# A change to a kernel

A Trainium2 kernel in raw Bass. Each change is traced through the code before it is run; then its result is given, and at the end why.

## The inputs

The reference program's inputs, by name, type and shape:

~~~text
L0_attn_x: float32 [8, 512, 128]
L0_attn_Wq: float32 [128, 128]
L0_attn_bq: float32 [128]
L0_attn_Wk: float32 [128, 128]
L0_attn_bk: float32 [128]
L0_attn_Wv: float32 [128, 128]
L0_attn_bv: float32 [128]
L0_attn_gamma: float32 [128]
L0_attn_beta: float32 [128]
L0_ffn_ln_scale: float32 [128]
L0_ffn_ln_bias: float32 [128]
L0_ffn_attn_w: float32 [128, 128]
L0_ffn_attn_b: float32 [128]
L0_ffn_gate_w: float32 [8, 128]
L0_ffn_w1: float32 [8, 128, 512]
L0_ffn_b1: float32 [8, 512]
L0_ffn_w2: float32 [8, 512, 128]
L0_ffn_b2: float32 [8, 128]
L0_ffn_next_w: float32 [128, 128]
L0_ffn_next_b: float32 [128]
~~~

## The kernel

This version passes the check below. Parts that the changes do not touch are left out, as marked.

~~~python
from contextlib import ExitStack
import concourse.bass as bass
from concourse import mybir
F32 = mybir.dt.float32
BF16 = mybir.dt.bfloat16
I32 = mybir.dt.int32
ALU = mybir.AluOpType
ACT = mybir.ActivationFunctionType
AX = mybir.AxisListType
P = 128
B, T, C = 8, 512, 128
HEADS, DH = 16, 8
E, HID = 8, 512
MB = 2
NT = B * T // P
TB = T // P
STEPS = B // MB
MT = NT // MB
LOADS = ((0, 2 * TB), (2 * TB, 2 * TB), (4 * TB, NT - 4 * TB))
GROUPS = ((0, 4 * TB), (4 * TB, 2 * TB), (6 * TB, 2 * TB))
FIRST = {t0 // TB: k for k, (t0, n) in enumerate(GROUPS)}
EC = T // 2
HC = HID // P
G = 4
NG = HEADS // G
PARTS = 3
VW = DH + 1
SPLIT = PARTS * PARTS * DH
MROW = SPLIT
LIVE = MROW + 1 + PARTS
BLOCK = 3
BAR_ROWS = 48
STACK = LIVE + BAR_ROWS
assert BAR_ROWS * BLOCK >= P and STACK <= P
QROWS = PARTS * DH + 1 + PARTS
BAR_KEYS = (0.0, 2.0 ** -37, 2.0 ** 13, 2.0 ** 63)
BAR_QUERIES = (-2.0 ** 62, -2.0 ** 12, -2.0 ** -38)
STORES = (PARTS + 1, 2 * PARTS - 1)
# ... lines 39 to 44 stand in the diff
TOP12 = -4096
class Tokens:
    def __init__(self, eng):
        self.eng, self.counts = eng, {}
    def next(self, sem, n=1):
        key = id(sem)
        count = self.counts.get(key, (sem, 0))[1] + n
        self.counts[key] = (sem, count)
        return count
    def settle(self):
        for sem, count in self.counts.values():
            self.eng.sem_inc(sem, -count)
        self.counts = {}
def rsqrt_newton(link, dve, y, t, a, steps):
    link(dve.tensor_scalar(t.bitcast(I32), a.bitcast(I32), 1, None, ALU.logical_shift_right))
    link(dve.tensor_scalar(y.bitcast(I32), t.bitcast(I32), -1, RSQRT_SEED, ALU.mult, ALU.add))
    for _ in range(steps):
        link(dve.tensor_tensor(t, y, y, ALU.mult))
        link(dve.tensor_tensor(t, t, a, ALU.mult))
        link(dve.tensor_scalar(t, t, -0.5, 1.5, ALU.mult, ALU.add))
        link(dve.tensor_tensor(y, y, t, ALU.mult))
def row_sum(link, dve, total, s16, s8, s4, s2, src):
    add = dve.tensor_tensor
    link(dve.tensor_reduce(s16, src.rearrange("p n (k l) -> p n l k", l=16), AX.X, ALU.add))
    v = s16.rearrange("p n (a b l) -> p n a b l", a=2, b=2)
    link(add(s8, v[:, :, :, 0, :], v[:, :, :, 1, :], ALU.add))
    link(add(s4, s8[:, :, 0, :], s8[:, :, 1, :], ALU.add))
    v = s4.rearrange("p n (a b) -> p n a b", b=2)
    link(add(s2, v[:, :, :, 0], v[:, :, :, 1], ALU.add))
    link(add(total, s2[:, :, 0], s2[:, :, 1], ALU.add))
# ... lines 75 to 77 left out
def build_program(nc, ctx, x, wq, wk, wv, wattn, wnext, w1, w2, cols, rows, out):
    def sb(name, shape, dt=F32, where=ctx):
        return where.enter_context(nc.sbuf_tensor(name, shape, dt))
    def sem(name):
        return ctx.enter_context(nc.semaphore(name))
# ... lines 83 to 86 left out
    mask_dram = nc.dram_tensor("mask_scratch", (NT, P), BF16, kind="Internal").ap()
    x_all = sb("x_all", [P, NT, C])
    xn_all = sb("xn_all", [P, NT, C])
    gate_all = sb("gate_all", [P, NT, C])
    v_all = sb("v_all", [P, NT, HEADS * VW])
    zero_all = sb("zero_all", [P, NT])
    live_all = sb("live_all", [P, NT])
    ones_b = sb("ones_b", [PARTS, T], BF16)
    ident = sb("ident", [P, P])
    ident_b = sb("ident_b", [P, P], BF16)
    bar_q = sb("bar_q", [BAR_ROWS, T], BF16)
    bar_k = sb("bar_k", [BAR_ROWS, T], BF16)
# ... lines 99 to 104 stand in the diff
    w1_sb = w1_room[:, :].rearrange("p (e h) -> p e h", e=E)
    w2_sb = w2_room[:, :].rearrange("p (e j d) -> p e j d", e=E, j=HC)
    def stack_of(room):
        return room[:, :].bitcast(BF16).rearrange("p (g h t) -> p g h t", g=NG, h=G)
# ... lines 109 to 115 stand in the diff
        for r in range(PARTS):
            n = QROWS if r == PARTS - 1 else PARTS * DH
            src = q_dram[bass.ds(b, 1), 0:n, G * g:G * g + G, :].rearrange("b r h t -> (b r) (h t)")
            sp.dma_start(qx[par][PARTS * DH * r:PARTS * DH * r + n, g].rearrange("p h t -> p (h t)"),
                         src).then_inc(stack_in[par][g], 16)
    def load_keys(sp, b, par, g):
        for r in range(PARTS):
            src = k_dram[bass.ds(b, 1), r:r + PARTS, :, G * g:G * g + G, :].rearrange("b p d h t -> (b p d) (h t)")
            sp.dma_start(kx[par][PARTS * DH * r:PARTS * DH * (r + 1), g].rearrange("p h t -> p (h t)"),
                         src).then_inc(stack_in[par][g], 16)
    def load_mask(sp, b, par, g, done):
        src = mask_dram[bass.ds(b * TB, TB), :].rearrange("n t -> (n t)")
        sp.dma_start(kx[par][MROW:MROW + 1, g],
                     src.unsqueeze(0).unsqueeze(0).broadcast_to([1, G, T])).then_inc(done, 16)
    def load_fixed(sp, par, g):
        sp.dma_start(kx[par][MROW + 1:LIVE, g],
                     ones_b[:, :].unsqueeze(1).broadcast_to([PARTS, G, T])).then_inc(fixed_in[par][g], 16)
# ... lines 133 to 138 stand in the diff
        def s1(name, shape, dt=F32):
            return sb(name, shape, dt, one)
        wq_sb, wk_sb, wv_sb = s1("wq_sb", [P, C]), s1("wk_sb", [P, C]), s1("wv_sb", [P, C])
        wattn_sb, wnext_sb = s1("wattn_sb", [P, C]), s1("wnext_sb", [P, C])
        cols_sb = s1("cols_sb", [P, cols.shape[1]])
        bq, bk, ln_scale, ln_bias, attn_b = (cols_sb[:, k:k + 1] for k in range(5))
        b2 = [cols_sb[:, 5 + e:6 + e] for e in range(E)]
        b1 = [[cols_sb[:, 5 + E + HC * e + j:6 + E + HC * e + j] for j in range(HC)] for e in range(E)]
        ones_p = s1("ones_p", [P, P], BF16)
        bias_rest = s1("bias_rest", [P, 2, C])
        bias_part = s1("bias_part", [P, PARTS, 2, C], BF16)
        bias_rows = s1("bias_rows", [P, 2, C], BF16)
        s16, s8, s4 = s1("s16", [P, NT, 16]), s1("s8", [P, NT, 2, 4]), s1("s4", [P, NT, 4])
        s2 = s1("s2", [P, NT, 2])
        win = s1("win", [P, NT, 4])
        small = s1("small", [P, 16, NT])
        cen, work = xn_all, gate_all
        quo = s1("quo", [P, TB, C])
        qhi = s1("qhi", [P, TB, C])
        qlo = s1("qlo", [P, TB, C])
        xl_st = s1("xl_st", [P, 2, TB, C])
        shift = s1("shift", [P, NT])
        xnT = s1("xnT", [P, 2, T])
        xlT = s1("xlT", [P, T])
        xaT = s1("xaT", [P, T])
        hid = s1("hid", [P, 2, HC, EC])
        eoT = s1("eoT", [P, T])
# ... lines 166 to 174 stand in the diff
        w_in, w_ffn_in = sem("w_in"), sem("w_ffn_in")
        blank, consts = sem("blank"), sem("consts")
        bars_ready = sem("bars_ready")
        dve_self, act_self = sem("dve_self"), sem("act_self")
        xn_ready, sums_ready = sem("xn_ready"), sem("sums_ready")
# ... lines 180 to 184 left out
        xa_done, h_done, eo_done, next_done = sem("xa_done"), sem("h_done"), sem("eo_done"), sem("next_done")
# ... lines 186 to 193 left out
        mask_ready, maskT_done, maskT_ready, mask_out = (sem(n) for n in (
            "mask_ready", "maskT_done", "maskT_ready", "mask_out"))
        mean, var, a, v2, y, y2, t, t2, s, sh, sl, r, nr, rem, t3 = (small[:, k, :] for k in range(15))
# ... lines 197 to 206 left out
        with nc.Block() as block:
            @block.sync
            def _(sp):
                for k, (t0, n) in enumerate(LOADS):
# ... lines 211 to 221 left out
                tok = Tokens(sp)
                for i in range(B - 1):
# ... lines 224 to 226 left out
                    if i == 1:
                        sp.wait_ge(bars_ready, 1)
                        for g in range(NG):
                            load_fixed(sp, 0, g)
# ... lines 231 to 236 stand in the diff
                pool.memset(ident_b[:, :], 0.0).then_inc(blank, 1)
                pool.memset(ones_p[:, :], 1.0).then_inc(blank, 1)
                pool.memset(ones_b[:, :], 1.0).then_inc(blank, 1)
# ... lines 240 to 248 left out
                pool.sem_inc(consts, 2)
                chain = [0]
                def link(ins):
                    chain[0] += 1
                    ins.then_inc(pool_self, 1)
                    pool.wait_ge(pool_self, chain[0])
# ... lines 255 to 260 left out
                for p in range(PARTS):
                    on_p = slice(32 * p, 32 * p + 1)
                    link(pool.tensor_copy(bias_rows[on_p, :, :], bias_part[on_p, p]))
                pool.sem_inc(bias_ready, 1)
# ... lines 265 to 267 left out
                def bar_rows():
# ... lines 269 to 279 left out
                    pool.sem_inc(bars_ready, 1)
# ... lines 281 to 297 left out
                def first_roots(tok, group):
# ... lines 299 to 317 left out
                    link(tt(s_, s_, t_, ALU.add))
                def root_halves(group):
                    at = slice(group[0], group[0] + group[1])
                    halves(s[:, at], sh[:, at], sl[:, at], t[:, at], t3[:, at])
                    pool.sem_inc(roots_ready, 1)
                def totals(tok, i):
                    at = slice(TB * i, TB * i + TB)
                    pool.wait_ge(lanes_ready, tok.next(lanes_ready))
                    v = s16[:, at, :].rearrange("p n (a b l) -> p n a b l", a=2, b=2)
                    link(tt(s8[:, at, :, :], v[:, :, :, 0, :], v[:, :, :, 1, :], ALU.add))
                    link(tt(s4[:, at, :], s8[:, at, 0, :], s8[:, at, 1, :], ALU.add))
                    v = s4[:, at, :].rearrange("p n (a b) -> p n a b", b=2)
                    link(tt(s2[:, at, :], v[:, :, :, 0], v[:, :, :, 1], ALU.add))
                    link(tt(rem[:, at], s2[:, at, 0], s2[:, at, 1], ALU.add))
                    link(pool.tensor_scalar(shift[:, at], rem[:, at], -1.0 / C, None, ALU.mult))
                    link(tt(shift[:, at], shift[:, at], y2[:, at], ALU.mult))
                    pool.sem_inc(sums_ready, 1)
                tok = Tokens(pool)
                for i in range(B):
# ... lines 337 to 343 left out
                    if i == 5:
                        root_halves(GROUPS[2])
                    if i == 1:
# ... lines 347 to 360 stand in the diff
                chain = [0]
                def link(ins):
                    chain[0] += 1
                    ins.then_inc(dve_self, 1)
                    dve.wait_ge(dve_self, chain[0])
                tt = dve.tensor_tensor
                def means(group):
                    at = slice(group[0], group[0] + group[1])
# ... lines 369 to 371 left out
                def centred(group):
                    t0, n = group
                    at = slice(t0, t0 + n)
                    xg = x_all[:, at, :]
                    link(tt(cen[:, at, :], xg, mean[:, at].unsqueeze(2).broadcast_to([P, n, C]), ALU.subtract))
                def variances(group):
                    at = slice(group[0], group[0] + group[1])
                    link(tt(work[:, at, :], cen[:, at, :], cen[:, at, :], ALU.mult))
                    link(dve.tensor_reduce(win[:, at, :], work[:, at, :].rearrange("p n (w k) -> p n w k", k=32),
                                           AX.X, ALU.add))
                    link(tt(var[:, at], win[:, at, 0], win[:, at, 1], ALU.add))
                    link(tt(var[:, at], var[:, at], win[:, at, 2], ALU.add))
                    link(tt(var[:, at], var[:, at], win[:, at, 3], ALU.add))
                    link(dve.tensor_scalar(a[:, at], var[:, at], 1.0 / C, 1e-5, ALU.mult, ALU.add))
                    link(dve.tensor_scalar(v2[:, at], var[:, at], (1.0 + 1e-5) / C, 1e-5 * 1e-5, ALU.mult, ALU.add))
                def seeds(group):
                    at = slice(group[0], group[0] + group[1])
                    both, bits, first = small[:, 2:4, at], small[:, 6:8, at], small[:, 4:6, at]
                    link(dve.tensor_scalar(bits.bitcast(I32), both.bitcast(I32), 1, None, ALU.logical_shift_right))
                    link(dve.tensor_scalar(first.bitcast(I32), bits.bitcast(I32), -1, RSQRT_SEED, ALU.mult, ALU.add))
                    dve.sem_inc(seeds_ready, 1)
                def roots(group):
# ... lines 394 to 407 left out
                    link(dve.scalar_tensor_tensor(out=rem_, in0=t_, scalar=-2.0, in1=rem_, op0=ALU.mult, op1=ALU.add))
# ... lines 409 to 411 left out
                    link(dve.scalar_tensor_tensor(out=s_, in0=t_, scalar=0.5, in1=s_, op0=ALU.mult, op1=ALU.add))
# ... lines 413 to 416 left out
                    dve.sem_inc(root_done, 1)
                def inverses(tok, group):
                    at = slice(group[0], group[0] + group[1])
# ... lines 420 to 422 left out
                def quotients(i):
                    tiles = slice(TB * i, TB * i + TB)
# ... lines 425 to 428 left out
                    for in0, by, in1, op, dst in (
                            (qhi, sh, cu, ALU.subtract, wu), (qlo, sh, wu, ALU.add, wu),
                            (qhi, sl, wu, ALU.add, wu), (qlo, sl, wu, ALU.add, wu),
                            (wu, nr, quo, ALU.add, xn_all[:, tiles, :])):
# ... lines 433 to 436 left out
                        link(ins)
                    dve.sem_inc(xn_ready, 1)
                def sums(i):
# ... lines 440 to 450 stand in the diff
                    dve.wait_ge(rest_ready, i + 1)
                def lows(tok, i):
                    dve.wait_ge(mid_ready, tok.next(mid_ready))
# ... lines 454 to 461 left out
                tok = Tokens(dve)
# ... lines 463 to 471 left out
                for i in range(B):
# ... lines 473 to 483 left out
                        seeds(GROUPS[2])
                    if i > 0:
                        rests(tok, i - 1)
# ... lines 487 to 495 stand in the diff
                link(dve.tensor_scalar(half[:, :, :], rows_sb[:, 2:4, :], 0.5, None, ALU.mult))
            @block.scalar
            def _(act):
                act.wait_ge(w_in, 16 * 6)
                act.wait_ge(consts, 1)
                act.sem_inc(vb_free, 1)
                for s in range(2):
                    act.sem_inc(parts_out[s][0], 16 * STORES[0])
                    act.sem_inc(parts_out[s][1], 16 * STORES[1])
                def second_norm(tok, i):
                    act.wait_ge(sums_ready, tok.next(sums_ready))
# ... lines 507 to 511 left out
                def norm_out(tok, n):
                    act.wait_ge(trx_done, tok.next(trx_done))
                    act.activation(xnT[:, n % 2, :], banks[:, TRX, :], ACT.Copy).then_inc(xnT_ready, 1)
                def second_out(tok):
                    act.wait_ge(trl_done, tok.next(trl_done))
                    act.activation(xlT[:, :], banks[:, TRL, :], ACT.Identity, bias=ln_bias,
                                   scale=ln_scale).then_inc(xlT_ready, 1)
                def product_out(tok):
                    act.wait_ge(xa_done, tok.next(xa_done))
                    act.activation(xaT[:, :], banks[:, XB, :], ACT.Identity, bias=attn_b).then_inc(xaT_ready, 1)
                def gelu_out(tok, i):
                    act.wait_ge(next_done, tok.next(next_done))
                    act.activation(gate_all[:, TB * i:TB * i + TB, :].rearrange("p n c -> p (n c)"), banks[:, VB, :],
# ... lines 525 to 531 left out
                def split(tok, i, o):
# ... lines 533 to 536 left out
                    act.activation(full[:, o, :], banks[:, QB + o, :], ACT.Relu, bias=bias)
                    act.activation(parts[:, i % 2, o, 0, :], banks[:, QB + o, :], ACT.Relu,
                                   bias=bias).then_inc(split_ready, 1)
                def values_out(tok, i):
                    act.wait_ge(v_done, tok.next(v_done))
                    at = slice(TB * i, TB * i + TB)
                    act.activation(v_all[:, at, :].rearrange("p n (h w) -> p n h w", w=VW)[:, :, :, 0:DH],
                                   banks[:, VB, :].rearrange("p (n h d) -> p n h d", n=TB, d=DH),
                                   ACT.Relu).then_inc(vb_free, 1)
                tok = Tokens(act)
# ... lines 547 to 553 left out
                values_out(tok, 0)
                for i in range(B):
                    n, last = i % STEPS, i == B - 1
                    if i > 0:
# ... lines 558 to 566 stand in the diff
                        for j in range(HC):
                            if j % 2 == 0:
                                act.wait_ge(h_done, tok.next(h_done))
                            ins = act.activation(hid[:, h, j, :],
                                                 banks[:, bank + j // 2, EC * (j % 2):EC * (j % 2) + EC],
                                                 ACT.Gelu, bias=b1[2 * n + h][j])
                        ins.then_inc(hid_ready, 1)
                    if last:
                        mids(tok, i)
                    if not last:
                        second_norm(tok, i + 1)
                    act.wait_ge(eo_done, tok.next(eo_done))
                    for h in range(2):
                        ins = act.activation(eoT[:, EC * h:EC * h + EC], banks[:, XB, EC * h:EC * h + EC],
                                             ACT.Identity, bias=b2[2 * n + h])
                    ins.then_inc(eoT_ready, 1)
                    if not last:
# ... lines 584 to 587 left out
            def _(pe):
                mm = pe.matmul
                pe.wait_ge(w_in, 16 * 6)
                pe.wait_ge(consts, 2)
                def normed(tok, i):
                    pe.wait_ge(xn_ready, tok.next(xn_ready))
                    for k in range(TB):
                        ins = pe.transpose(banks[:, TRX, P * k:P * k + P], xn_all[:, TB * i + k, :], ident[:, :])
                    ins.then_inc(trx_done, 1)
                def second_normed(tok, i):
                    pe.wait_ge(xl_ready, tok.next(xl_ready))
                    for k in range(TB):
                        ins = pe.transpose(banks[:, TRL, P * k:P * k + P], xl_st[:, i % 2, k, :], ident[:, :])
                    ins.then_inc(trl_done, 1)
                def projections(tok, i):
                    xT = xnT[:, i % 2, :]
                    mm(banks[:, QB, :], wq_sb[:, :], xT, start=True, stop=True).then_inc(q_done, 1)
                    mm(banks[:, KB, :], wk_sb[:, :], xT, start=True, stop=True).then_inc(k_done, 1)
                    pe.wait_ge(vb_free, tok.next(vb_free))
                    bias_first(0)
                    for k in range(TB):
                        ins = mm(banks[:, VB, P * k:P * k + P], xT[:, P * k:P * k + P], wv_sb[:, :],
                                 start=False, stop=(k == TB - 1))
                    ins.then_inc(v_done, 1)
                def attn_product(tok, n):
                    pe.wait_ge(xlT_ready, tok.next(xlT_ready))
                    mm(banks[:, XB, :], wattn_sb[:, :], xlT[:, :], start=True, stop=False)
                    if n > 0:
                        pe.wait_ge(xnT_ready, tok.next(xnT_ready))
                    mm(banks[:, XB, :], ident[:, :], xnT[:, n % 2, :], start=False, stop=True).then_inc(xa_done, 1)
                def bias_first(row):
                    return mm(banks[:, VB, :], ones_p[:, :],
                              bias_rows[:, row:row + 1, :].broadcast_to([P, TB, C]), start=True, stop=False)
                def hold(n):
# ... lines 622 to 627 stand in the diff
                    for k in range(TB):
                        ins = mm(banks[:, VB, P * k:P * k + P], eoT[:, P * k:P * k + P], wnext_sb[:, :],
                                 start=False, stop=(k == TB - 1))
                    ins.then_inc(next_done, 1)
                tok = Tokens(pe)
                pe.wait_ge(bias_ready, 1)
                pe.wait_ge(root_done, 1)
                hold(HELD)
# ... lines 636 to 638 left out
                second_normed(tok, 0)
                attn_product(tok, 0)
                for i in range(B):
# ... lines 642 to 651 stand in the diff
                    for h in range(2):
                        bank = H0B if h == 0 else QB
                        if h == 1:
                            pe.wait_ge(vb_free, tok.next(vb_free))
                        for j in range(HC):
                            ins = mm(banks[:, bank + j // 2, EC * (j % 2):EC * (j % 2) + EC],
                                     w1_sb[:, 2 * n + h, P * j:P * j + P], xaT[:, EC * h:EC * h + EC],
# ... lines 659 to 670 stand in the diff
                        normed(tok, i + 1)
# ... lines 672 to 686 stand in the diff
            at = c * T
            for k, heads in parts_of:
                for h in heads:
                    KPLACE[k, h] = at
                    at += T - P * k
# ... lines 692 to 705 stand in the diff
        ots = s2b("ots", [P, T])
        rec = s2b("rec", [P, TB, G, 2])
        att = s2b("att", [P, TB, C])
        res = s2b("res", [P, TB, C])
        seed = s2b("seed", [P, 2, TB])
        newton = s2b("newton", [P, TB])
        mix = s2b("mix", [P, 2, TB, C])
        mixed = s2b("mixed", [P, TB, C])
        gate = s2b("gate", [P, TB, C])
        last_gate = s2b("last_gate", [P, TB, C])
        factors = s2b("factors", [P, 2, TB, C])
        stats = s2b("stats2", [P, TB, 6])
        aggr = s2b("aggr2", [P, TB, 2])
        bits = s2b("bits", [P, TB])
        mrow_in = [sem("mrow_in0"), sem("mrow_in1")]
        s_done, s_free = sem("s_done"), sem("s_free")
        mparts_ready, mt_done, mT_ready = (sem(n) for n in ("mparts_ready", "mt_done", "mT_ready"))
        st_done, exp_done = sem("st_done"), sem("exp_done")
# ... lines 724 to 730 left out
        with nc.Block() as block:
            @block.sync
            def _(sp):
                def maxima(tok, par, g):
                    sp.wait_ge(mT_ready, tok.next(mT_ready))
                    sp.dma_start(qx[par][MROW + 1:LIVE, g].rearrange("p h (n t) -> p (h n) t", t=P),
                                 mT[:, g % 2, :]).then_inc(mrow_in[g % 2], 16)
# ... lines 738 to 741 left out
                def batch(tok, b):
                    par, last = b % 2, b == B - 1
# ... lines 744 to 747 left out
                    for g in range(NG):
                        if g < NG - 1:
                            maxima(tok, par, g + 1)
                        elif not last:
                            maxima(tok, 1 - par, 0)
                        if not last:
# ... lines 754 to 756 left out
                            if b == 1:
                                store_keys(sp, B - 1, range(g, 2 * PARTS - 1, NG))
                        if g == 0 and b >= 2:
                            store(tok, b - 2)
                    if last:
# ... lines 762 to 770 left out
                tok = Tokens(sp)
# ... lines 772 to 774 left out
                maxima(tok, 0, 0)
# ... lines 776 to 778 left out
            def _(pool):
                tt = pool.tensor_tensor
                chain = [0]
                def link(ins):
                    chain[0] += 1
# ... lines 784 to 790 stand in the diff
                    link(tt(mneg[:, 1], mneg[:, 0], part[0], ALU.subtract))
                    link(pool.tensor_copy(part[1], mneg[:, 1]))
                    tt(part[2], mneg[:, 1], part[1], ALU.subtract).then_inc(mparts_ready, 1)
                def values_in(b, g):
                    pool.tensor_copy(vg[:, g, :, :, VW * (g % 2):VW * (g % 2 + 1)],
                                     v_all[:, b * TB:b * TB + TB, G * VW * g:G * VW * (g + 1)].rearrange(
                                         "p n (h w) -> p n h w", w=VW))
                def normalise(tok):
                    var, y = seed[:, 0], seed[:, 1]
                    pool.wait_ge(stats_ready, tok.next(stats_ready))
                    for _ in range(3):
                        link(tt(newton[:, :], y, y, ALU.mult))
                        link(tt(newton[:, :], newton[:, :], var, ALU.mult))
                        link(pool.tensor_scalar(newton[:, :], newton[:, :], -0.5, 1.5, ALU.mult, ALU.add))
# ... lines 805 to 807 left out
                    pool.sem_inc(res_free, 1)
                def gate_in(tok, b):
# ... lines 810 to 812 left out
                    link(tt(into[:, :, :], into[:, :, :], gel, ALU.add))
                def scaled():
                    link(tt(mix[:, 0], mix[:, 1], half[:, 0:1, :].broadcast_to([P, TB, C]), ALU.mult))
                    link(tt(mix[:, 1], mix[:, 0], half[:, 1:2, :].broadcast_to([P, TB, C]), ALU.add))
                def mix_out(b):
                    at = bass.ds(b * TB, TB)
                    link(tt(mix[:, 0], mix[:, 1], gate[:, :, :], ALU.mult))
                    pool.sem_inc(gate_free, 1)
                    if b > 0:
                        pool.wait_ge(out_stored, 16 * b)
                    tt(mixed[:, :, :], mix[:, 0], x_all[:, at, :], ALU.add).then_inc(out_ready, 1)
                def last_factors(tok, b):
                    at = bass.ds(b * TB, TB)
                    link(tt(factors[:, 1], last_gate[:, :, :], half[:, 1:2, :].broadcast_to([P, TB, C]), ALU.mult))
                    link(tt(factors[:, 1], factors[:, 1], x_all[:, at, :], ALU.add))
                    link(tt(factors[:, 0], last_gate[:, :, :], half[:, 0:1, :].broadcast_to([P, TB, C]), ALU.mult))
                    pool.sem_inc(factors_ready, 1)
                def batch(tok, b):
                    first, last = b == 0, b == B - 1
                    for g in range(NG):
                        if not (last and g >= NG - 2):
                            maxima(NG * b + g + 2)
                        if g == 0 and not first:
                            values_in(b, NG - 1)
                        if g > 0 and not last:
# ... lines 838 to 844 left out
                        if last and g == 2:
                            gate_in(tok, b)
                            last_factors(tok, b)
                        if g == 3 and not first:
                            mix_out(b - 1)
# ... lines 850 to 862 stand in the diff
            def _(dve):
                chain = [0]
                def link(ins):
                    chain[0] += 1
                    ins.then_inc(dve_self, 1)
                    dve.wait_ge(dve_self, chain[0])
                tt = dve.tensor_tensor
                slots = [0]
                def chunk(tok, u, c):
                    q, heads = SCHUNKS[c]
                    w = P * (q + 1)
                    dve.wait_ge(s_done, tok.next(s_done))
                    dve.tensor_reduce(mx[:, u % 2, heads[0]:heads[-1] + 1, q],
                                      banks[:, S0 + slots[0] % SLOTS, 0:w * len(heads)].rearrange(
                                          "p (h k) -> p h k", k=w), AX.X, ALU.max).then_inc(s_free, 1)
                    slots[0] += 1
                def attended(tok, pair):
                    dve.wait_ge(otr_done, tok.next(otr_done))
                    v = banks[:, S0 + slots[0] % SLOTS, :].rearrange("p (n j w) -> p n j w", n=TB, j=G)[
                        :, :, :, 0:VP].rearrange("p n j (u w) -> p n j u w", u=2)
                    link(dve.reciprocal(rec[:, :, :, :], v[:, :, :, :, DH]))
                    for u in range(2):
                        at = G * DH * (2 * pair + u)
                        ins = tt(att[:, :, at:at + G * DH].rearrange("p n (j d) -> p n j d", d=DH), v[:, :, :, u, 0:DH],
                                 rec[:, :, :, u].unsqueeze(3).broadcast_to([P, TB, G, DH]), ALU.mult)
                    ins.then_inc(s_free, 1)
                    slots[0] += 1
                def last_rows():
                    link(dve.tensor_scalar(seed[:, 0], aggr[:, :, 1], 1e-8, None, ALU.add))
                    rsqrt_newton(link, dve, seed[:, 1], bits[:, :], seed[:, 0], 3)
                    dve.wait_ge(factors_ready, 2)
                    for k in range(0, TB, 2):
# ... lines 895 to 900 left out
                        tt(mixed[:, two, :], res[:, two, :], factors[:, 1, two, :], ALU.add).then_inc(half_out, 1)
                def batch_stats(tok, b, piece):
                    if piece == 0:
                        dve.wait_ge(res_free, tok.next(res_free))
                        dve.wait_ge(s_free, SLOTS + slots[0])
# ... lines 906 to 919 left out
                    if piece == 3:
                        link(dve.tensor_scalar(seed[:, 0], aggr[:, :, 1], 1e-8, None, ALU.add))
                        rsqrt_newton(link, dve, seed[:, 1], bits[:, :], seed[:, 0], 0)
                        dve.sem_inc(stats_ready, 1)
                def batch(tok, b):
                    first, last = b == 0, b == B - 1
                    for g in range(NG):
                        for c in range(NS):
                            if not (last and g >= NG - 2):
                                chunk(tok, g + 2, c)
# ... lines 930 to 933 left out
                            if not first:
                                for piece, at in enumerate(((0, 9), (1, 3), (1, 6), (1, 9))):
                                    if (g, c) == at:
                                        batch_stats(tok, b - 1, piece)
                    if last:
                        dve.wait_ge(s_free, SLOTS + slots[0])
                        attended(tok, 1)
                        for piece in range(3):
                            batch_stats(tok, b, piece)
                        last_rows()
# ... lines 944 to 952 stand in the diff
            def _(act):
                places = [0]
                def bank():
                    places[0] += 1
                    return ST0 + (places[0] - 1) % RING
                def maxima(tok, u):
                    act.wait_ge(mt_done, tok.next(mt_done))
                    act.activation(mT[:, u % 2, :], banks[:, bank(), :].bitcast(BF16)[0:PARTS * G * TB, 0:P],
                                   ACT.Copy).then_inc(exp_done, 1)
                    act.wait_ge(exp_done, RING + places[0])
                    act.sem_inc(mT_ready, 1)
# ... lines 964 to 968 left out
                def output(tok):
                    act.wait_ge(ot_done, tok.next(ot_done))
                    act.activation(ots[:, :], banks[:, OT, :], ACT.Copy).then_inc(ots_ready, 1)
                def batch(tok, b):
                    first, last = b == 0, b == B - 1
                    for g in range(NG):
                        for j in range(NK):
# ... lines 976 to 980 left out
                            act.activation(pt[:, T * j:T * j + T], banks[:, bank(), :],
# ... lines 982 to 990 left out
                    if last:
                        output(tok)
                act.sem_inc(exp_done, RING)
                act.sem_inc(gate_free, 1)
                tok = Tokens(act)
                maxima(tok, 0)
# ... lines 997 to 999 left out
            def _(pe):
                mm = pe.matmul
                slots, places = [0], [0]
                def slot(tok):
                    pe.wait_ge(s_free, tok.next(s_free))
                    slots[0] += 1
                    return S0 + (slots[0] - 1) % SLOTS
                def place(tok):
                    pe.wait_ge(exp_done, tok.next(exp_done))
                    places[0] += 1
                    return ST0 + (places[0] - 1) % RING
                def chunk(tok, par, u, c):
                    q, heads = SCHUNKS[c]
                    g, w = u % NG, P * (q + 1)
                    by = par if u < NG else 1 - par
                    bank = slot(tok)
                    for i, h in enumerate(heads):
                        o = banks[:, bank, w * i:w * i + w]
                        if q > 0:
                            mm(o[:, 0:w - P], qx[by][0:LIVE, g, h, P * q:P * q + P], kx[by][0:LIVE, g, h, 0:w - P],
                               start=True, stop=True)
# ... lines 1021 to 1026 stand in the diff
                                 ident_b[:, :]).then_inc(mt_done, 1)
                def keys(tok, par, g, j):
                    bank, at = place(tok), 0
                    for k, heads in KCHUNKS[j]:
                        n = T - P * k
                        for h in heads:
                            o = banks[:, bank, at:at + n]
                            if k < TB - 1:
                                mm(o[:, P:n], kx[par][0:LIVE, g, h, P * k:P * k + P],
                                   qx[par][0:LIVE, g, h, P * k + P:T], start=True, stop=True)
                            ins = mm(o[:, 0:P], kx[par][0:STACK, g, h, P * k:P * k + P],
                                     qx[par][0:STACK, g, h, P * k:P * k + P], start=True, stop=True)
                            at += n
                    ins.then_inc(st_done, 1)
                def values(u, part):
                    g = u % NG
                    blocks, behind = part
                    pe.wait_ge(exp_done, shown(u, behind - 1))
                    for k in blocks:
                        n = T - P * k
                        for h in range(G):
                            ins = mm(banks[32 * h:32 * h + VP, OT, P * k:T], vg[:, g, k, h, :],
                                     pt[:, KPLACE[k, h]:KPLACE[k, h] + n], start=(k == 0 and g % 2 == 0),
                                     stop=(k == TB - 1 and g % 2 == 1), skip_group_check=True)
                    ins.then_inc(early_free if part is EARLY else late_free if g % 2 == 0 else ot_done, 1)
                def outputs(tok):
                    bank = slot(tok)
                    pe.wait_ge(ots_ready, tok.next(ots_ready))
                    for k in range(TB):
                        ins = pe.transpose(banks[:, bank, P * k:P * k + P], ots[:, P * k:P * k + P], ident[:, :])
                    ins.then_inc(otr_done, 1)
                def batch(tok, b):
                    par, first, last = b % 2, b == 0, b == B - 1
                    for g in range(NG):
                        u = NG * b + g
                        ahead = u + 2 < UNITS
                        pe.wait_ge(mrow_in[g % 2], tok.next(mrow_in[g % 2], 16))
                        if ahead:
                            if u + 2 < 2 * NG:
                                pe.wait_ge(fixed_in[(u + 2) // NG][(u + 2) % NG], 48)
                            loaded = stack_in[par if g + 2 < NG else 1 - par][(g + 2) % NG]
                            pe.wait_ge(loaded, tok.next(loaded, UNIT_DMAS))
# ... lines 1069 to 1074 left out
                        if ahead:
                            chunk(tok, par, g + 2, 2)
                        keys(tok, par, g, 3)
                        if ahead:
                            chunk(tok, par, g + 2, 3)
                        if u > 0:
                            values(u - 1, LATE)
                        if ahead:
                            chunk(tok, par, g + 2, 4)
                        if u + 1 < UNITS:
                            maxima(tok, g + 1)
                        keys(tok, par, g, 4)
                        if ahead:
                            chunk(tok, par, g + 2, 5)
                        keys(tok, par, g, 5)
                        if ahead:
                            chunk(tok, par, g + 2, 6)
# ... lines 1092 to 1094 left out
                        if ahead:
                            chunk(tok, par, g + 2, 7)
                            chunk(tok, par, g + 2, 8)
                        keys(tok, par, g, 7)
                        if ahead:
                            chunk(tok, par, g + 2, 9)
                        keys(tok, par, g, 8)
                        values(u, EARLY)
                        keys(tok, par, g, 9)
                        if ahead:
                            chunk(tok, par, g + 2, 10)
                    if last:
# ... lines 1107 to 1121 stand in the diff
_ROWS = ["L0_attn_bv", "L0_ffn_next_b", "L0_attn_gamma", "L0_attn_beta"]
def kernel(**inputs):
    import numpy as np
    import concourse.bacc as bacc
    from concourse.bass_utils import run_bass_kernel_spmd
    a = {k: np.asarray(v) for k, v in inputs.items()}
    b1 = a["L0_ffn_b1"].reshape(E * HC, P)
# ... lines 1129 to 1146 left out
~~~

## The check

Each version is built for the chip and then run in the instruction-level simulator with its race detector on. The run must end, and the outputs must be finite and agree with the reference within bounds. A version can fail by a data race, a semaphore race, a deadlock, NaN or inf, wrong values, a read of memory that it has not written, or a refusal by the build. The simulator fills memory that was never written with NaN and refuses most reads of bytes that still belong to an earlier tile.

## Change 1, to the kernel above

~~~diff
--- before.py
+++ after.py
@@ -39,6 +39,8 @@
 BIG = 2.0 ** 100
 HELD = 22
 LATE_ROWS = {2: 6}
+MASKED = (B // 2 + 1, B - 1)
+FIRST_PLACES = ((1, 2, 3, 5, 6, 7), (1, 2, 4, 5, 6))
 IDLE_PRODUCTS = 8
 SCALE = float(DH) ** -0.5
 RSQRT_SEED = 0x5F3759DF
@@ -99,6 +101,7 @@
     q_fixed = sb("q_fixed", [HEADS, 1 + PARTS, T], BF16)
     rows_sb = sb("rows_sb", [P, 4, C])
     half = sb("half", [P, 2, C])
+    mx = sb("mx", [P, 2, G, TB])
     UNIT_DMAS = 16 * (2 * PARTS + 1)
     w1_room, w2_room = sb("w1_room", [P, E * HID]), sb("w2_room", [P, E * HC * C])
     assert NG * G * T == 2 * E * HID == 2 * E * HC * C
@@ -109,7 +112,7 @@
     q_own, k_own = sb("q_own", [P, E * HID]), sb("k_own", [P, E * HID])
     qx, kx = [stack_of(q_own), stack_of(w1_room)], [stack_of(k_own), stack_of(w2_room)]
     stack_in = [[sem(f"stack_in{par}_{g}") for g in range(NG)] for par in range(2)]
-    mask_in = sem("first_mask_in")
+    mask_in = sem("second_mask_out")
     fixed_in = [[sem(f"fixed_in{par}_{g}") for g in range(NG)] for par in range(2)]
     banks = ctx.enter_context(nc.psum_tensor("banks", [P, 8, 512], F32))
     def load_queries(sp, b, par, g):
@@ -133,6 +136,10 @@
         for stack, bar in ((kx[par], bar_k), (qx[par], bar_q)):
             sp.dma_start(stack[LIVE:STACK, g],
                          bar[:, :].unsqueeze(1).broadcast_to([BAR_ROWS, G, T])).then_inc(fixed_in[par][g], 16)
+    SCHUNKS = ([(3, (h,)) for h in range(G)] + [(2, (h,)) for h in range(G)]
+               + [(1, (0, 1)), (1, (2, 3)), (0, tuple(range(G)))])
+    NS = len(SCHUNKS)
+    AHEAD = 2
     SLOTS, RING = 4, 3
     S0, ST0, OT = 0, SLOTS, SLOTS + RING
     with ExitStack() as one:
@@ -166,9 +173,11 @@
         full = s1("full", [P, 2, T])
         rest = s1("rest", [P, 2, T])
         mask_b = s1("mask_b", [P, NT], BF16)
-        maskT = s1("maskT", [NT, P], BF16)
+        maskT = s1("maskT", [NT // 2, 2, P], BF16)
         parts = s1("parts", [P, 2, 2, PARTS, T], BF16)
         TRX, TRL, QB, KB, VB, XB, H0B = range(7)
+        FIRST_BANKS = (TRL, TRX)
+        first_done, first_free = sem("first_done"), sem("first_free")
         x_in = [sem(f"x_in{k}") for k in range(len(LOADS))]
         rows_in, bias_ready = sem("rows_in"), sem("bias_ready")
         pool_self = sem("pool_self")
@@ -231,6 +240,12 @@
                     if 2 <= i < 2 + NG:
                         load_queries(sp, 0, 0, i - 2)
                         load_keys(sp, 0, 0, i - 2)
+                    if i == B // 2:
+                        sp.wait_ge(maskT_ready, 1)
+                        sp.dma_start(mask_dram[0:NT // 2, :], maskT[:, 0]).then_inc(mask_out, 16)
+                        sp.wait_ge(mask_out, 16)
+                        for g in range(NG):
+                            load_mask(sp, 0, 0, g, stack_in[0][g])
             @block.gpsimd
             def _(pool):
                 pool.memset(ident[:, :], 0.0).then_inc(blank, 1)
@@ -347,14 +362,9 @@
                         first_roots(tok, GROUPS[1])
                     if i == 4:
                         first_roots(tok, GROUPS[2])
-                pool.wait_ge(maskT_ready, 1)
-                pool.dma_start(mask_dram, maskT[:, :]).then_inc(mask_out, 16)
-                pool.wait_ge(mask_out, 16)
-                for g in range(NG):
-                    load_mask(pool, 0, 0, g, mask_in)
-                pool.wait_ge(mask_in, 16 * NG)
-                for g in range(NG):
-                    pool.sem_inc(stack_in[0][g], 16)
+                pool.wait_ge(maskT_ready, 2)
+                pool.dma_start(mask_dram[NT // 2:NT, :], maskT[:, 1]).then_inc(mask_in, 16)
+                pool.wait_ge(mask_in, 16)
                 pool.sem_inc(blank, -10)
             @block.vector
             def _(dve):
@@ -440,11 +450,20 @@
                     tiles = slice(TB * i, TB * i + TB)
                     dve.tensor_reduce(s16[:, tiles, :], xn_all[:, tiles, :].rearrange("p n (k l) -> p n l k", l=16),
                                       AX.X, ALU.add).then_inc(lanes_ready, 1)
-                def masks():
-                    dve.wait_ge(sums_ready, B)
-                    link(dve.tensor_scalar(zero_all[:, :], rem[:, :], 0.0, None, ALU.is_equal))
-                    link(dve.tensor_scalar(live_all[:, :], zero_all[:, :], -1.0, 1.0, ALU.mult, ALU.add))
-                    dve.tensor_scalar(mask_b[:, :], zero_all[:, :], -BIG, None, ALU.mult).then_inc(mask_ready, 1)
+                def masks(part):
+                    at = slice(NT // 2 * part, NT // 2 * (part + 1))
+                    dve.wait_ge(sums_ready, B // 2 * (part + 1))
+                    link(dve.tensor_scalar(zero_all[:, at], rem[:, at], 0.0, None, ALU.is_equal))
+                    link(dve.tensor_scalar(live_all[:, at], zero_all[:, at], -1.0, 1.0, ALU.mult, ALU.add))
+                    dve.tensor_scalar(mask_b[:, at], zero_all[:, at], -BIG, None, ALU.mult).then_inc(mask_ready, 1)
+                def first_maxima(tok, u, chunks):
+                    for c in chunks:
+                        q, heads = SCHUNKS[c]
+                        w = P * (q + 1)
+                        dve.wait_ge(first_done, tok.next(first_done))
+                        dve.tensor_reduce(mx[:, u, heads[0]:heads[-1] + 1, q],
+                                          banks[:, FIRST_BANKS[c % 2], 0:w * len(heads)].rearrange(
+                                              "p (h k) -> p h k", k=w), AX.X, ALU.max).then_inc(first_free, 1)
                 def rests(tok, i):
                     dve.wait_ge(split_ready, tok.next(split_ready, 2))
                     tt(rest[:, :, :], full[:, :, :], parts[:, i % 2, :, 0, :], ALU.subtract).then_inc(rest_ready, 1)
@@ -487,9 +506,15 @@
                     if i == 1:
                         dve.wait_ge(x_in[2], 16)
                         statistics(GROUPS[1])
-                masks()
+                    if i == B // 2:
+                        masks(0)
+                masks(1)
+                first_maxima(tok, 0, range(NS))
                 lows(tok, B - 2)
+                first_maxima(tok, 1, range(3))
                 rests(tok, B - 1)
+                first_maxima(tok, 1, range(3, NS))
+                dve.wait_ge(first_free, AHEAD * NS)
                 lows(tok, B - 1)
                 link(dve.memset(banks[:, OT, :], 0.0))
                 dve.wait_ge(rows_in, 16)
@@ -558,9 +583,9 @@
                         split(tok, i, 0)
                         split(tok, i, 1)
                         values_out(tok, i)
-                    if last:
-                        act.wait_ge(maskT_done, 1)
-                        act.activation(maskT[:, :], banks[:, TRX, :].bitcast(BF16)[0:NT, 0:P],
+                    if i in MASKED:
+                        act.wait_ge(maskT_done, tok.next(maskT_done))
+                        act.activation(maskT[:, MASKED.index(i)], banks[:, TRX, :].bitcast(BF16)[0:NT // 2, 0:P],
                                        ACT.Copy).then_inc(maskT_ready, 1)
                     for h in range(2):
                         bank = H0B if h == 0 else QB
@@ -622,6 +647,21 @@
                     for _ in range(n):
                         mm(banks[:, TRX, :], ones_p[:, :], bias_rows[:, 0:1, :].broadcast_to([P, TB, C]),
                            start=True, stop=True)
+                def first_chunk(u, c):
+                    if c == 1:
+                        pe.wait_ge(maskT_ready, u + 1)
+                    if c > 1:
+                        pe.wait_ge(first_free, NS * u + c - 1)
+                    q, heads = SCHUNKS[c]
+                    w = P * (q + 1)
+                    for k, h in enumerate(heads):
+                        o = banks[:, FIRST_BANKS[c % 2], w * k:w * k + w]
+                        if q > 0:
+                            mm(o[:, 0:w - P], qx[0][0:LIVE, u, h, P * q:P * q + P], kx[0][0:LIVE, u, h, 0:w - P],
+                               start=True, stop=True)
+                        ins = mm(o[:, w - P:w], qx[0][0:STACK, u, h, P * q:P * q + P],
+                                 kx[0][0:STACK, u, h, w - P:w], start=True, stop=True)
+                    ins.then_inc(first_done, 1)
                 def next_product():
                     pe.wait_ge(eoT_ready, tok.next(eoT_ready))
                     bias_first(1).then_inc(w2_done, 1)
@@ -642,10 +682,17 @@
                     n = i % STEPS
                     if i > 0:
                         projections(tok, i)
-                    if i == B - 1:
-                        pe.wait_ge(mask_ready, 1)
-                        pe.transpose(banks[:, TRX, :].bitcast(BF16)[0:NT, 0:P], mask_b[:, :],
+                    if i in MASKED:
+                        part = MASKED.index(i)
+                        pe.wait_ge(mask_ready, part + 1)
+                        pe.transpose(banks[:, TRX, :].bitcast(BF16)[0:NT // 2, 0:P],
+                                     mask_b[:, NT // 2 * part:NT // 2 * (part + 1)],
                                      ident_b[:, :]).then_inc(maskT_done, 1)
+                    ahead = i >= B - AHEAD
+                    if ahead:
+                        u = i - (B - AHEAD)
+                        pe.wait_ge(fixed_in[0][u], 48)
+                        pe.wait_ge(stack_in[0][u], UNIT_DMAS)
                     pe.wait_ge(xaT_ready, tok.next(xaT_ready))
                     if i == 0:
                         pe.wait_ge(w_ffn_in, 32)
@@ -659,12 +706,19 @@
                                      start=True, stop=True)
                             if j % 2 == 1:
                                 ins.then_inc(h_done, 1)
+                            if ahead and HC * h + j in FIRST_PLACES[0]:
+                                first_chunk(u, FIRST_PLACES[0].index(HC * h + j))
                     for h in range(2):
                         pe.wait_ge(hid_ready, tok.next(hid_ready))
                         for j in range(HC):
                             ins = mm(banks[:, XB, EC * h:EC * h + EC], w2_sb[:, 2 * n + h, j, :],
                                      hid[:, h, j, :], start=(j == 0), stop=(j == HC - 1))
-                    ins.then_inc(eo_done, 1)
+                            if h == 1 and j == HC - 1:
+                                ins.then_inc(eo_done, 1)
+                            if ahead and HC * h + j in FIRST_PLACES[1]:
+                                first_chunk(u, len(FIRST_PLACES[0]) + FIRST_PLACES[1].index(HC * h + j))
+                    if ahead and i < B - 1:
+                        pe.wait_ge(first_free, NS * (u + 1))
                     if i < B - 1:
                         hold(LATE_ROWS.get(i + 1, 0))
                         second_normed(tok, i + 1)
@@ -672,15 +726,14 @@
                     next_product()
                     if i < B - 1:
                         attn_product(tok, i + 1)
+                pe.wait_ge(first_free, AHEAD * NS)
                 hold(IDLE_PRODUCTS)
     with ExitStack() as two:
         def s2b(name, shape, dt=F32):
             return sb(name, shape, dt, two)
-        SCHUNKS = ([(3, (h,)) for h in range(G)] + [(2, (h,)) for h in range(G)]
-                   + [(1, (0, 1)), (1, (2, 3)), (0, tuple(range(G)))])
         KCHUNKS = ([((0, (h,)),) for h in range(G)] + [((2, (0, 1)),), ((2, (2, 3)),)]
                    + [((1, (h,)), (3, (h,))) for h in range(G)])
-        NS, NK = len(SCHUNKS), len(KCHUNKS)
+        NK = len(KCHUNKS)
         EARLY, LATE = ((0, 2), 6), ((1, 3), NK)
         KPLACE = {}
         for c, parts_of in enumerate(KCHUNKS):
@@ -692,14 +745,13 @@
             assert at == (c + 1) * T
         UNITS = B * NG
         def released(u):
-            return SLOTS + NS * (u + 1) + max(0, (u - 2) // 2)
+            return SLOTS + NS * (u + 1 - AHEAD) + max(0, (u - 2) // 2)
         def shown(u, j):
             ahead = 1 if j < 4 or u == UNITS - 1 else 2
             return RING + ahead + (NK + 1) * u + j + 1
         VP = 2 * VW
         vg = s2b("vg", [P, NG, TB, G, VP])
         pt = s2b("pt", [P, NK * T])
-        mx = s2b("mx", [P, 2, G, TB])
         mneg = s2b("mneg", [P, 2, G * TB])
         mparts = s2b("mparts", [P, 2, P], BF16)
         mT = s2b("mT", [PARTS * G * TB, 2, P], BF16)
@@ -784,7 +836,8 @@
                     ins.then_inc(pool_self, 1)
                     pool.wait_ge(pool_self, chain[0])
                 def maxima(u):
-                    pool.wait_ge(s_free, released(u))
+                    if u >= AHEAD:
+                        pool.wait_ge(s_free, released(u))
                     part = [mparts[:, u % 2, G * TB * p:G * TB * (p + 1)] for p in range(PARTS)]
                     link(pool.tensor_scalar(mneg[:, 0], mx[:, u % 2].rearrange("p h n -> p (h n)"), -1.0, None, ALU.mult))
                     link(pool.tensor_copy(part[0], mneg[:, 0]))
@@ -850,13 +903,13 @@
                     if last:
                         pool.wait_ge(out_stored, 16 * b)
                         pool.sem_inc(factors_ready, 1)
+                link(pool.memset(mparts[:, :, :], 0.0))
+                tok = Tokens(pool)
+                for u in range(AHEAD):
+                    maxima(u)
                 link(pool.memset(vg[:, :, :, :, :], 0.0))
                 for g in range(NG):
                     values_in(0, g)
-                link(pool.memset(mparts[:, :, :], 0.0))
-                tok = Tokens(pool)
-                for u in range(2):
-                    maxima(u)
                 for b in range(B):
                     batch(tok, b)
             @block.vector
@@ -944,9 +997,6 @@
                 dve.sem_inc(s_free, SLOTS)
                 dve.sem_inc(res_free, 1)
                 tok = Tokens(dve)
-                for u in range(2):
-                    for c in range(NS):
-                        chunk(tok, u, c)
                 for b in range(B):
                     batch(tok, b)
             @block.scalar
@@ -1021,6 +1071,9 @@
                         ins = mm(o[:, w - P:w], qx[by][0:STACK, g, h, P * q:P * q + P],
                                  kx[by][0:STACK, g, h, w - P:w], start=True, stop=True)
                     ins.then_inc(s_done, 1)
+                def hold(n):
+                    for _ in range(n):
+                        mm(banks[:, S0, :], qx[0][0:LIVE, 0, 0, 0:P], kx[0][0:LIVE, 0, 0, :], start=True, stop=True)
                 def maxima(tok, u):
                     pe.wait_ge(mparts_ready, tok.next(mparts_ready))
                     pe.transpose(banks[:, place(tok), :].bitcast(BF16)[:, 0:P], mparts[:, u % 2],
@@ -1107,15 +1160,10 @@
                         values(UNITS - 1, LATE)
                         outputs(tok)
                 tok = Tokens(pe)
-                for u in range(2):
-                    pe.wait_ge(fixed_in[0][u], 48)
-                    pe.wait_ge(stack_in[0][u], tok.next(stack_in[0][u], UNIT_DMAS))
-                    for c in range(NS):
-                        chunk(tok, 0, u, c)
-                        mm(banks[:, ST0 + RING - 1, :], qx[0][0:LIVE, u, 0, 0:P], kx[0][0:LIVE, u, 0, :],
-                           start=True, stop=True)
-                        if (u, c) == (1, 5):
-                            maxima(tok, 0)
+                for u in range(AHEAD):
+                    tok.next(stack_in[0][u], UNIT_DMAS)
+                hold(IDLE_PRODUCTS)
+                maxima(tok, 0)
                 for b in range(B):
                     batch(tok, b)
 _COLS = ["L0_attn_bq", "L0_attn_bk", "L0_ffn_ln_scale", "L0_ffn_ln_bias", "L0_ffn_attn_b"]
~~~

### Trace

1. Hunks in order.
- Constants `MASKED` = (5, 7) and `FIRST_PLACES` (6 + 5 = 11 places).
- `mx` moves to the outer scope. `mask_in` is renamed. `SCHUNKS` and `NS` = 11 move up, and `AHEAD` = 2 is new.
- `maskT` becomes [16, 2, 128]. `FIRST_BANKS` = (TRL, TRX) = banks 1 and 0. `first_done` and `first_free` are new.
- SP at i == 4 stores the first half of the mask and loads the mask rows. Pool stores the second half.
- DVE gains `masks(part)` and `first_maxima`. ACT copies the mask at i = 5 and 7.
- PE gains `first_chunk`, the mask transposes, and waits at i = 6 and 7.
- Phase two: `released` shifts, Pool's prologue is reordered, the 22 early DVE chunks go, and PE gains its own `hold`.

2. Space in phase one. The outer tensors come to 144512 bytes per partition: x, xn and gate 49152, v_all 18432, the four weight and stack rooms 65536, the rest 11392, with `mx` 128. The phase-one tensors come to about 62324, with `parts` 12288, `hid` 8192 and `maskT` 512. The total is about 206836 against about 208 KiB. The growth of 384 bytes fits.

3. Mask shapes. `mask_b[:, 16*part:16*(part+1)]` is [128, 16], and its transpose is [16, 128] bf16 in TRX. ACT copies `[0:NT // 2, 0:P]` into `maskT[:, idx]`, and the DMA target is 16 rows of `mask_dram`. These agree. SP reads half 0 while ACT may write half 1, and those bytes are disjoint. Batch 0 needs rows 0..3, all in the first half, which SP waits for with `mask_out` 16.

4. Does the mask transpose at i = 5 overlap other TRX use? Before it, `attn_product(5)` has waited for `xnT_ready`. After it, `normed(6)` follows the `hid_ready` waits, and ACT issues the mask copy before those gelus in its FIFO. At i = 7 no `normed` follows, and chunk 1 waits for `maskT_ready` 2. TRX is guarded.

5. `first_chunk` banks. For u = 0 (i = 6), c = 0 writes TRL after `xlT_ready`. c = 1 writes TRX after `xnT_ready`. c = 2 waits for `first_free` ≥ 1, and c = 10 for ≥ 9, the release of chunk 8 in the same bank. Before `second_normed(7)`, PE waits for 11. For u = 1, c = 2 waits for 12 and c = 10 for 20. The last `hold` waits for 22. The open accumulation groups sit in XB (5), and the hidden layer uses banks 6, 7, 2 and 3. The Trainium skill places the `first_mm` clear within one bank, so nothing in XB is lost.

6. Operands of the early chunks. `stack_in[0][u]` reaches 112 from three query, three key and one mask DMA. Queries and keys for u = 0 and 1 are issued at SP i = 2 and 3, and the masks at i = 4. `fixed_in` 48 comes from `load_fixed`. `qx[0]` and `kx[0]` lie in `q_own` and `k_own`, apart from the FFN weights. All are written before the read.

7. Can it deadlock? PE at i = 6, place 3, needs the DVE's first reduction. That follows `masks(1)`, hence `sums_ready` 8, hence DVE iteration 7. The printed part of it is `rests(6)`, fed by `split(6)`, which follows `projections(6)` ahead of the early chunks. The call sites of `mids` and the `lows` inside the loop are left out, so that part is not settled by a line; the ending `lows(B - 2)`, `rests(B - 1)` suggests `lows(5)` there, needing only an earlier `mids(5)`. At i = 7 the DVE takes chunks 0..2, then `rests(7)`. ACT's `mids(7)` comes after the gelus, whose `h_done` increments PE reaches through places 3 and 5..7. Place 5 needs 13 and place 6 needs 14, and `split_ready` was given earlier. No cycle shows.

8. SP at i = 4 waits for `maskT_ready` 1, given in ACT iteration 5. `split(5)` there needs the parity-1 store of batch 3, issued in an earlier SP iteration. This wait closes.

9. Phase-two counts. `released(2)` = 4 + 11 = 15: four slots plus unit 2's reductions. PE and DVE both start `slots` at 0, so the banks match. Pool's `maxima(0)` and `maxima(1)` read `mx` across the block end, after DVE waited for `first_free` 22. DVE's chunk of unit 2 rewrites `mx[:, 0]` only after PE's `mrow_in[0]` wait, which follows Pool's read.

10. PE's new `hold` reads `qx[0][0:LIVE, 0, 0]`, while SP's `maxima(0, 0)` writes rows 73..75. That DMA follows `mT_ready`, which follows PE's own transpose, issued after the holds, and matmuls complete in order. Bank S0 has no reader at that time.

11. Pool's prologue. Before, the order was memset `vg`, `values_in(0, g)`, memset `mparts`, `maxima(0)`, `maxima(1)`. So every `mparts_ready` increment came after the `vg` writes in Pool's queue. Now it is memset `mparts`, `maxima(0)`, `maxima(1)`, then `link(pool.memset(vg...))` and four `values_in(0, g)`. `values_in` is a bare `pool.tensor_copy` with no `then_inc`. What now tells PE that `vg` is filled?

12. Follow PE in batch 0, g = 0, u = 0. It waits for `mrow_in[0]` (from Pool's `maxima(0)`), the stacks, `s_free` (from DVE) and `exp_done` (from ACT). `maxima(tok, g + 1)` takes `mparts_ready` 2, which Pool gives in `maxima(1)`, before the `vg` memset. Then comes `values(0, EARLY)`, whose only wait is `pe.wait_ge(exp_done, shown(u, behind - 1))`. It reads `vg[:, 0, k, h, :]` for k = 0 and 2.

13. Could another engine carry the order? Pool's next `mparts_ready` (3) is in `maxima(2)`, after `values_in`, but PE takes 3 only in unit 1. `res_free`, `gate_free`, `out_ready` and `factors_ready` come later still, and `pool_self` is awaited by Pool alone in the printed lines. ACT's `exp_done` follows PE's `st_done`, and DVE's `s_free` follows `s_done`. PE lines 1069 to 1074 and 1092 to 1094 are left out, but no printed Pool increment after `values_in(0, 0)` and before `maxima(2)` exists for them to await. So PE's read of `vg` group 0 is unordered with Pool's write of it. The block end helped `mx`, but both accesses here are inside block two.

14. Weighing. The early chunks, banks and counts hold where printed. The reordered prologue removed the only edge from the `vg` writes to `values(0, EARLY)`. Pool may well finish first in time, so values need not be wrong, but nothing orders the SBUF accesses. The hidden `lows`/`mids` placement leaves a smaller risk of deadlock. The forecast is a data race on `vg`, reported at unit 0's early products.

Verdict before the run: it fails with a data race (chance of passing: 22 in 100).

### Result

The version failed with a data race.

~~~text
RaceCondition: Single-core race (core 0)
READ(vg) without proper synchronization with prior op WRITE(vg) which is Pool instruction #195, but this READ is only synchronized with Pool instructions through #194.
Prior Instruction I-2332 :  PL Memset out=[dt.float32@vg_set:[[1152, 128], [1, 1152]]] mode=Const constant=0  update:S[pool_self2]++1
Current Instruction I-4914 :  PE Matmult wait:S[exp_done]>=11 out=[dt.float32@banks_set+3584:[[4096, 18], [1, 512]]] in=[dt.float32@pt_set:[[5120, 128], [1, 512]], dt.float32@vg_set:[[1152, 128], [1, 18]]] start_tensor_calc=True stop_tensor_calc=False tile_size=(128, 32) tile_position=(0, 0) 
~~~

## Trying a fix

Steps 11 to 13 found this. Pool #195 is the `vg` memset; #194 is the increment in `maxima(1)`, the latest Pool instruction ordered before I-4914. `exp_done` ≥ 11 is `shown(0, 5)`. The writes must precede an awaited increment, and `mparts_ready` 2 is one.

~~~diff
--- before.py
+++ after.py
@@ -906,9 +906,10 @@
                 link(pool.memset(mparts[:, :, :], 0.0))
                 tok = Tokens(pool)
-                for u in range(AHEAD):
-                    maxima(u)
+                maxima(0)
                 link(pool.memset(vg[:, :, :, :, :], 0.0))
                 for g in range(NG):
                     values_in(0, g)
+                for u in range(1, AHEAD):
+                    maxima(u)
                 for b in range(B):
                     batch(tok, b)
~~~

PE takes `mparts_ready` 2 in unit 0 before `values(0, EARLY)`. With `maxima(1)` last, its linked instructions and final increment come after the memset and all four copies. `maxima(0)` stays first, and no count or space total changes. Pool waits for nothing from PE in between, so no cycle arises. The remaining risk is a later fault, in the shifted `s_free` counts or in left-out lines, that the race hid. Chance of passing: 85 in 100.

The patched version passed the check.

The run confirms the cause: the race on `vg` is gone and no second fault showed; the patched version was not run on a chip. The patch cures the fault by adding the missing order. It gives up only running `maxima(1)` ahead of the `vg` fill; `maxima(0)` stays early. The early chunks, the mask halves and the new `hold` passed together, so none is proven alone.

## Why change 1 failed

The rule, shown by the message, is that a read must be ordered after every earlier write of its bytes; queue position on the writing engine alone gives the reader nothing.

Before the change, both prologue `maxima` calls stood after the `vg` memset and the four `values_in(0, g)`, so the `mparts_ready` counts that PE took covered those writes too.

The increment at the end of `maxima(1)` serves again as that cover on a chip: the Trainium skill has each Q7 core take its instructions in order and has completion wait for all eight cores. The failing version is exposed on a chip as well, since the skill calls unsynchronized access a real hazard. Whether Pool would lose the race in time was not run.

The trace in hindsight. Steps 11 to 13 decided it: they compared the two Pool prologues, placed PE's second `mparts_ready` count before the `vg` writes, and ruled out the other printed edges.

Step 7 guessed at the hidden `lows` and `mids` calls, and step 8 relied on an unprinted store. The patched version keeps those lines and passes, so neither deadlocks in the simulator. That pass also supports the early chunks, the mask halves and the PE `hold` there, taken together, but says nothing about a chip.

To carry over. When a producer's prologue is reordered, list for each buffer it fills the semaphore count that the consumer takes before its first read, and check that this increment still comes after the writes. Here an increment meant for `mparts` was also the only cover for `vg`.
